# A change to a kernel

A Trainium2 kernel in Tile. Each change is traced through the code before it is run; then its result is given, and at the end why.

## The inputs

From the reference program:

~~~python
kernel_name = 'mk_recurrent_d1_jaxref_r4_7b965c'
~~~

The reference program's inputs, by name, type and shape:

~~~text
L0_attn_x: float32 [4, 1024, 256]
L0_attn_time_mix_k: float32 [256]
L0_attn_time_mix_v: float32 [256]
L0_attn_time_mix_r: float32 [256]
L0_attn_time_decay: float32 [256]
L0_attn_time_first: float32 [256]
L0_attn_Wk: float32 [256, 256]
L0_attn_Wv: float32 [256, 256]
L0_attn_Wr: float32 [256, 256]
L0_attn_Wo: float32 [256, 256]
L0_attn_ln_w: float32 [256]
L0_attn_ln_b: float32 [256]
L0_ffn_router_weight: float32 [8, 256]
L0_ffn_correction_bias: float32 [8]
L0_ffn_w_gate: float32 [8, 256, 128]
L0_ffn_w_up: float32 [8, 256, 128]
L0_ffn_w_down: float32 [8, 128, 256]
L0_ffn_sw_gate: float32 [256, 128]
L0_ffn_sw_up: float32 [256, 128]
L0_ffn_sw_down: float32 [128, 256]
~~~

## The kernel

This version passes the check below.

~~~python
from contextlib import ExitStack
import concourse.bass as bass
import concourse.tile as tile
from concourse import mybir
from concourse.bass import ts
from concourse.masks import make_identity
from concourse._compat import with_exitstack
F32 = mybir.dt.float32
AF = mybir.ActivationFunctionType
ALU = mybir.AluOpType
AX = mybir.AxisListType
EPS = 1e-05
MK, MV, MR, DECAY, FIRST, LNW, LNB = range(7)
@with_exitstack
def rwkv_times_moe_kernel(
    ctx: ExitStack,
    tc: tile.TileContext,
    x: bass.AP,
    vecs: bass.AP,
    WkT: bass.AP,
    WvT: bass.AP,
    WrT: bass.AP,
    WoT: bass.AP,
    routerT: bass.AP,
    correction_bias: bass.AP,
    w_gate: bass.AP,
    w_up: bass.AP,
    w_down: bass.AP,
    sw_gate: bass.AP,
    sw_up: bass.AP,
    sw_down: bass.AP,
    out: bass.AP,
):
    nc = tc.nc
    P = 128
    B, T, C = x.shape
    E, _, I = w_gate.shape
    CC = C // P
    G = 512
    NT = G // P
    GPB = T // G
    NG = B * GPB
    NGRP = 2
    EPG = E // NGRP
    assert C == 2 * P and I == P and EPG == 4 and T % G == 0
    const = ctx.enter_context(tc.tile_pool(name="const", bufs=1))
    wts = ctx.enter_context(tc.tile_pool(name="wts", bufs=1))
    tok = ctx.enter_context(tc.tile_pool(name="tok", bufs=2))
    chan = ctx.enter_context(tc.tile_pool(name="chan", bufs=2))
    ffn = ctx.enter_context(tc.tile_pool(name="ffn", bufs=3))
    small = ctx.enter_context(tc.tile_pool(name="small", bufs=2))
    ps_tr = ctx.enter_context(tc.tile_pool(name="ps_tr", bufs=2, space=bass.MemoryType.PSUM))
    ps_mm = ctx.enter_context(tc.tile_pool(name="ps_mm", bufs=4, space=bass.MemoryType.PSUM))
    ps_dn = ctx.enter_context(tc.tile_pool(name="ps_dn", bufs=2, space=bass.MemoryType.PSUM))
    def load_x(g):
        b, h = divmod(g, GPB)
        xg = tok.tile([P, NT, C], F32, tag="xg", name=f"xg_{g}", bufs=3)
        nc.sync.dma_start(xg, x[b, ts(h, G), :].rearrange("(n p) c -> p n c", p=P))
        return xg
    x_tiles = {0: load_x(0)}
    vec = const.tile([P, CC, 7], F32, tag="vec", name="vec")
    nc.scalar.dma_start(vec, vecs)
    rw = const.tile([P, CC, E], F32, tag="rw", name="rw")
    nc.scalar.dma_start(rw, routerT.rearrange("(c p) e -> p c e", p=P))
    cbias = const.tile([P, E], F32, tag="cbias", name="cbias")
    nc.scalar.dma_start(cbias, correction_bias.partition_broadcast(P))
    ident = const.tile([P, P], F32, tag="ident", name="ident")
    make_identity(nc, ident)
    eps_t = const.tile([P, 1], F32, tag="eps", name="eps")
    nc.gpsimd.memset(eps_t, EPS)
    before = const.tile([P, E, E], F32, tag="before", name="before")
    nc.gpsimd.memset(before, 0.0)
    for e in range(1, E):
        nc.gpsimd.memset(before[:, e, 0:e], 1.0)
    gate_sb, up_sb, down_sb = [], [], []
    def load_expert(n, wg, wu, wd):
        tg = wts.tile([P, CC, I], F32, tag=f"wg{n}", name=f"wg{n}")
        tu = wts.tile([P, CC, I], F32, tag=f"wu{n}", name=f"wu{n}")
        td = wts.tile([P, C], F32, tag=f"wd{n}", name=f"wd{n}")
        nc.gpsimd.dma_start(tg, wg.rearrange("(c p) i -> p c i", p=P))
        nc.gpsimd.dma_start(tu, wu.rearrange("(c p) i -> p c i", p=P))
        nc.gpsimd.dma_start(td, wd)
        gate_sb.append(tg)
        up_sb.append(tu)
        down_sb.append(td)
    def load_square(name, w):
        t = wts.tile([P, CC, C], F32, tag=name, name=name)
        nc.gpsimd.dma_start(t, w.rearrange("(c p) d -> p c d", p=P))
        return t
    load_expert(0, sw_gate, sw_up, sw_down)
    load_expert(1, w_gate[0], w_up[0], w_down[0])
    wk, wv, wr = load_square("wk", WkT), load_square("wv", WvT), load_square("wr", WrT)
    for e in range(1, E):
        load_expert(e + 1, w_gate[e], w_up[e], w_down[e])
        if e == 1:
            wo = load_square("wo", WoT)
    decay = const.tile([P, CC], F32, tag="decay", name="decay")
    first = const.tile([P, CC], F32, tag="first", name="first")
    nc.scalar.activation(first, vec[:, :, FIRST], AF.Exp)
    nc.scalar.activation(decay, vec[:, :, DECAY], AF.Sigmoid)
    state = {}
    def normalize(dst, src, g, which):
        mv = small.tile([P, NT, nc.vector.BN_AGGR_DIM], F32, tag=f"mv{which}", name=f"mv{which}_{g}")
        for n in range(NT):
            st = small.tile([P, nc.vector.BN_STATS_DIM], F32, tag="st", name=f"st{which}_{g}_{n}", bufs=4)
            nc.vector.bn_stats(st, src[:, n, :])
            nc.vector.bn_aggr(mv[:, n, :], st)
        rstd = small.tile([P, NT], F32, tag=f"rstd{which}", name=f"rstd{which}_{g}")
        nc.scalar.activation(rstd, mv[:, :, 1], AF.Sqrt, bias=eps_t)
        nc.vector.reciprocal(rstd, rstd)
        for n in range(NT):
            nc.vector.tensor_scalar(
                dst[:, n, :], src[:, n, :], mv[:, n, 0:1], rstd[:, n : n + 1], ALU.subtract, ALU.mult
            )
    def prep_norm1(g):
        xn = tok.tile([P, NT, C], F32, tag="xn", name=f"xn_{g}")
        normalize(xn, x_tiles[g], g, 1)
        state[g] = {"xn": xn}
    def prep_norm2(g):
        xt = tok.tile([P, NT, C], F32, tag="xt", name=f"xt_{g}")
        normalize(xt, state[g]["xn"], g, 2)
        state[g]["xt"] = xt
    def transposed(src, c, name):
        tr = ps_tr.tile([P, G], F32, tag="tr", name=name)
        for n in range(NT):
            nc.tensor.transpose(tr[:, ts(n, P)], src[:, n, ts(c, P)], ident)
        return tr
    def prep_xnT(g):
        xnT = chan.tile([P, CC, G], F32, tag="xnT", name=f"xnT_{g}")
        for c in range(CC):
            tr = transposed(state[g]["xn"], c, f"trn_{g}_{c}")
            nc.scalar.copy(xnT[:, c, :], tr)
        state[g]["xnT"] = xnT
    def prep_xtT(g):
        xtT = chan.tile([P, CC, G + 1], F32, tag="xtT", name=f"xtT_{g}")
        if g % GPB == 0:
            nc.vector.memset(xtT[:, :, 0:1], 0.0)
        else:
            nc.vector.tensor_copy(xtT[:, :, 0:1], state[g - 1]["xtT"][:, :, G : G + 1])
        for c in range(CC):
            tr = transposed(state[g]["xt"], c, f"trt_{g}_{c}")
            nc.scalar.activation(
                xtT[:, c, 1 : G + 1], tr, AF.Identity,
                bias=vec[:, c, LNB : LNB + 1], scale=vec[:, c, LNW : LNW + 1],
            )
        state[g]["xtT"] = xtT
    def prep_scores(g):
        xnT = state[g]["xnT"]
        lg = ps_tr.tile([P, G], F32, tag="tr", name=f"lg_{g}")
        for n in range(NT):
            for c in range(CC):
                nc.tensor.matmul(
                    lg[:, ts(n, E)], xnT[:, c, ts(n, P)], rw[:, c, :], start=(c == 0), stop=(c == CC - 1)
                )
        sc = small.tile([P, NT, E], F32, tag="sc", name=f"sc_{g}")
        nc.scalar.activation(sc.rearrange("p n e -> p (n e)"), lg[:, : NT * E], AF.Sigmoid)
        state[g]["sc"] = sc
    def prep_route(g):
        sc = state[g]["sc"]
        def st(shape, tag):
            return small.tile([P, *shape], F32, tag=tag, name=f"{tag}_{g}")
        tt = nc.vector.tensor_tensor
        choice = st([NT, E], "choice")
        tt(choice, sc, cbias.unsqueeze(1).to_broadcast([P, NT, E]), ALU.add)
        q = choice.rearrange("p n (g a b) -> p (n g) a b", g=NGRP, a=2)
        hi, lo = st([NT * NGRP, 2], "hi"), st([NT * NGRP, 2], "lo")
        tt(hi, q[:, :, :, 0], q[:, :, :, 1], ALU.max)
        tt(lo, q[:, :, :, 0], q[:, :, :, 1], ALU.min)
        top1, top2, alt = st([NT * NGRP], "top1"), st([NT * NGRP], "top2"), st([NT * NGRP], "alt")
        tt(top1, hi[:, :, 0], hi[:, :, 1], ALU.max)
        tt(top2, hi[:, :, 0], hi[:, :, 1], ALU.min)
        tt(alt, lo[:, :, 0], lo[:, :, 1], ALU.max)
        tt(top2, top2, alt, ALU.max)
        tt(top1, top1, top2, ALU.add)
        gs = top1.rearrange("p (n g) -> p n g", g=NGRP)
        gmask = st([NT, NGRP], "gmask")
        tt(gmask[:, :, 0], gs[:, :, 0], gs[:, :, 1], ALU.is_ge)
        tt(gmask[:, :, 1], gs[:, :, 0], gs[:, :, 1], ALU.is_lt)
        masked = st([NT, E], "masked")
        tt(
            masked.rearrange("p n (g k) -> p n g k", g=NGRP),
            choice.rearrange("p n (g k) -> p n g k", g=NGRP),
            gmask.unsqueeze(3).to_broadcast([P, NT, NGRP, EPG]),
            ALU.mult,
        )
        mine = masked.unsqueeze(3).to_broadcast([P, NT, E, E])
        other = masked.unsqueeze(2).to_broadcast([P, NT, E, E])
        ahead, tied = st([NT, E, E], "ahead"), st([NT, E, E], "tied")
        tt(ahead, other, mine, ALU.is_gt)
        tt(tied, other, mine, ALU.is_equal)
        tt(tied, tied, before.unsqueeze(1).to_broadcast([P, NT, E, E]), ALU.mult)
        tt(ahead, ahead, tied, ALU.add)
        rank = st([NT, E], "rank")
        nc.vector.tensor_reduce(rank, ahead, AX.X, ALU.add)
        w = st([NT, E], "w")
        nc.vector.scalar_tensor_tensor(w, rank, 2.0, sc, ALU.is_lt, ALU.mult)
        den = st([NT], "den")
        nc.vector.tensor_reduce(den, w, AX.X, ALU.add)
        nc.vector.tensor_scalar(den, den, 1e-20, None, ALU.add)
        nc.vector.reciprocal(den, den)
        comb = st([NT, E], "comb")
        tt(comb, w, den.unsqueeze(2).to_broadcast([P, NT, E]), ALU.mult)
        state[g]["comb"] = comb
    PREP = [prep_norm1, prep_norm2, prep_xnT, prep_xtT, prep_scores, prep_route]
    def mix_diff(g):
        xtT = state[g]["xtT"]
        d = chan.tile([P, CC, G], F32, tag="d", name=f"d_{g}")
        nc.gpsimd.tensor_tensor(d, xtT[:, :, 1 : G + 1], xtT[:, :, 0:G], ALU.subtract)
        state[g]["d"] = d
    def mix(g, which):
        xtT, d = state[g]["xtT"], state[g]["d"]
        m = chan.tile([P, CC, G], F32, tag=f"mix{which}", name=f"mix{which}_{g}", bufs=1)
        for c in range(CC):
            nc.vector.scalar_tensor_tensor(
                m[:, c, :], d[:, c, :], vec[:, c, which : which + 1], xtT[:, c, 0:G], ALU.mult, ALU.add
            )
        state[g][which] = m
    def project(w, src, dc, name):
        ps = ps_mm.tile([P, G], F32, tag="mm", name=name)
        for c in range(CC):
            nc.tensor.matmul(ps, w[:, c, ts(dc, P)], src[:, c, :], start=(c == 0), stop=(c == CC - 1))
        return ps
    def recur(g, dc):
        st = state[g]
        if dc == 0:
            st["S"] = chan.tile([P, CC, G], F32, tag="S", name=f"S_{g}")
            st["A"] = chan.tile([P, CC, G], F32, tag="A", name=f"A_{g}")
        k_ps = project(wk, st[MK], dc, f"k_{g}_{dc}")
        r_ps = project(wr, st[MR], dc, f"r_{g}_{dc}")
        v_ps = project(wv, st[MV], dc, f"v_{g}_{dc}")
        r_sb = ffn.tile([P, G], F32, tag="r", name=f"rs_{g}_{dc}", bufs=2)
        nc.scalar.activation(r_sb, r_ps, AF.Sigmoid)
        S, A = st["S"][:, dc, :], st["A"][:, dc, :]
        initial = 0.0 if g % GPB == 0 else state[g - 1]["S"][:, dc, G - 1 : G]
        nc.vector.tensor_tensor_scan(
            S, decay[:, dc : dc + 1].to_broadcast([P, G]), k_ps, initial, ALU.mult, ALU.add
        )
        nc.vector.scalar_tensor_tensor(A, S, first[:, dc : dc + 1], k_ps, ALU.mult, ALU.add)
        nc.vector.tensor_tensor(A, A, v_ps, ALU.mult)
        nc.gpsimd.tensor_tensor(A, A, r_sb, ALU.mult)
    def project_out(g):
        A, xn = state[g]["A"], state[g]["xn"]
        s = tok.tile([P, NT, C], F32, tag="s", name=f"s_{g}")
        for h in range(NT // 2):
            ps = ps_dn.tile([P, 2, C], F32, tag="dn", name=f"y_{g}_{h}")
            for j in range(2):
                for c in range(CC):
                    nc.tensor.matmul(
                        ps[:, j, :], A[:, c, ts(2 * h + j, P)], wo[:, c, :], start=(c == 0), stop=(c == CC - 1)
                    )
            nc.vector.tensor_tensor(s[:, 2 * h : 2 * h + 2, :], ps, xn[:, 2 * h : 2 * h + 2, :], ALU.add)
        state[g]["s"] = s
    def expert_in(g, n):
        xnT = state[g]["xnT"]
        g_ps = ps_mm.tile([P, G], F32, tag="mm", name=f"g_{g}_{n}")
        u_ps = ps_mm.tile([P, G], F32, tag="mm", name=f"u_{g}_{n}")
        for ps, w in ((g_ps, gate_sb[n]), (u_ps, up_sb[n])):
            for c in range(CC):
                nc.tensor.matmul(ps, w[:, c, :], xnT[:, c, :], start=(c == 0), stop=(c == CC - 1))
        sig = ffn.tile([P, G], F32, tag="sig", name=f"sig_{g}_{n}")
        nc.scalar.activation(sig, g_ps, AF.Sigmoid)
        h = ffn.tile([P, G], F32, tag="h", name=f"h_{g}_{n}")
        nc.vector.tensor_tensor(h, sig, g_ps, ALU.mult)
        nc.vector.tensor_tensor(h, h, u_ps, ALU.mult)
        return h
    def expert_out(g, n, h):
        if n == 0:
            state[g]["acc"] = tok.tile([P, NT, C], F32, tag="acc", name=f"acc_{g}")
        acc = state[g]["acc"]
        for half in range(NT // 2):
            ps = ps_dn.tile([P, 2, C], F32, tag="dn", name=f"dn_{g}_{n}_{half}")
            for j in range(2):
                nc.tensor.matmul(ps[:, j, :], h[:, ts(2 * half + j, P)], down_sb[n], start=True, stop=True)
            if n == 0:
                nc.scalar.copy(acc[:, 2 * half : 2 * half + 2, :], ps)
                continue
            comb = state[g]["comb"]
            for j in range(2):
                i = 2 * half + j
                nc.vector.scalar_tensor_tensor(
                    acc[:, i, :], ps[:, j, :], comb[:, i, n - 1 : n], acc[:, i, :], ALU.mult, ALU.add
                )
    def finish(g):
        b, hb = divmod(g, GPB)
        st = state[g]
        acc, s, xg = st["acc"], st["s"], x_tiles.pop(g)
        o = tok.tile([P, NT, C], F32, tag="o", name=f"o_{g}")
        for half in range(NT // 2):
            sl = slice(2 * half, 2 * half + 2)
            nc.scalar.activation(o[:, sl, :], acc[:, sl, :], AF.Sigmoid)
            nc.gpsimd.tensor_tensor(o[:, sl, :], o[:, sl, :], acc[:, sl, :], ALU.mult)
            nc.gpsimd.tensor_tensor(o[:, sl, :], o[:, sl, :], s[:, sl, :], ALU.mult)
            nc.gpsimd.tensor_tensor(o[:, sl, :], o[:, sl, :], xg[:, sl, :], ALU.add)
            nc.sync.dma_start(
                out[b, hb * G + half * (G // 2) : hb * G + (half + 1) * (G // 2), :].rearrange(
                    "(n p) c -> p n c", p=P
                ),
                o[:, sl, :],
            )
    for step in PREP:
        step(0)
    if NG > 1:
        x_tiles[1] = load_x(1)
    for g in range(NG):
        if g + 2 < NG:
            x_tiles[g + 2] = load_x(g + 2)
        mix_diff(g)
        nxt = g + 1 if g + 1 < NG else None
        def prep(i):
            return [(PREP[i], (nxt,))] if nxt is not None else []
        between = {
            0: [(mix, (g, MK)), (mix, (g, MR))],
            1: [(mix, (g, MV)), *prep(0)],
            2: [(recur, (g, 0))],
            3: prep(1),
            4: [(recur, (g, 1))],
            5: prep(2),
            6: [(project_out, (g,)), *prep(3)],
            7: prep(4),
            8: prep(5),
        }
        pending = None
        for n in range(E + 1):
            h = expert_in(g, n)
            if pending is not None:
                expert_out(g, *pending)
            pending = (n, h)
            for fn, args in between.get(n, []):
                fn(*args)
        expert_out(g, *pending)
        finish(g)
        state.pop(g - 1, None)
_VECS = ["time_mix_k", "time_mix_v", "time_mix_r", "time_decay", "time_first", "ln_w", "ln_b"]
def kernel(**inputs):
    import numpy as _np
    import concourse.bacc as _bacc
    import concourse.tile as _tile
    from concourse import mybir as _mybir
    from concourse.bass_utils import run_bass_kernel_spmd as _run
    a = {k: _np.asarray(v) for k, v in inputs.items()}
    vecs = _np.stack([a["L0_attn_" + n] for n in _VECS]).reshape(len(_VECS), -1, 128).transpose(2, 1, 0)
    ins = {
        "x": a["L0_attn_x"],
        "vecs": vecs,
        "WkT": a["L0_attn_Wk"].T,
        "WvT": a["L0_attn_Wv"].T,
        "WrT": a["L0_attn_Wr"].T,
        "WoT": a["L0_attn_Wo"].T,
        "routerT": a["L0_ffn_router_weight"].T,
        "correction_bias": a["L0_ffn_correction_bias"],
        "w_gate": a["L0_ffn_w_gate"],
        "w_up": a["L0_ffn_w_up"],
        "w_down": a["L0_ffn_w_down"],
        "sw_gate": a["L0_ffn_sw_gate"],
        "sw_up": a["L0_ffn_sw_up"],
        "sw_down": a["L0_ffn_sw_down"],
    }
    nc = _bacc.Bacc("TRN2", target_bir_lowering=False, num_devices=1)
    arrays, args = {}, []
    for name, v in ins.items():
        v = _np.ascontiguousarray(v)
        arrays[f"in_{name}"] = v
        args.append(nc.dram_tensor(f"in_{name}", v.shape, _mybir.dt.from_np(v.dtype), kind="ExternalInput").ap())
    shape = a["L0_attn_x"].shape
    args.append(nc.dram_tensor("out_0", shape, _mybir.dt.float32, kind="ExternalOutput").ap())
    with _tile.TileContext(nc) as tc:
        rwkv_times_moe_kernel(tc, *args)
    r = _run(nc, [arrays], core_ids=[0])
    return r.results[0]["out_0"]
~~~

## The check

Each version is built for the chip and then run in the instruction-level simulator with its race detector on. The run must end, and the outputs must be finite and agree with the reference within bounds. A version can fail by a data race, a semaphore race, a deadlock, NaN or inf, wrong values, a read of memory that it has not written, or a refusal by the build. The simulator fills memory that was never written with NaN and refuses most reads of bytes that still belong to an earlier tile. Tile gives a tile its slot at its first write; tiles of one tag take their slots in the order in which the code first writes them, while other ready work may be reordered; a deadlock over slots is found when the kernel is built.

## Change 1, to the kernel above

~~~diff
--- before.py
+++ after.py
@@ -2,15 +2,18 @@
 import concourse.bass as bass
 import concourse.tile as tile
 from concourse import mybir
-from concourse.bass import ts
+from concourse.bass import ds, ts
 from concourse.masks import make_identity
 from concourse._compat import with_exitstack
 F32 = mybir.dt.float32
+I32 = mybir.dt.int32
 AF = mybir.ActivationFunctionType
 ALU = mybir.AluOpType
 AX = mybir.AxisListType
+ENG = mybir.EngineType
 EPS = 1e-05
 MK, MV, MR, DECAY, FIRST, LNW, LNB = range(7)
+LOW = -1e30
 @with_exitstack
 def rwkv_times_moe_kernel(
     ctx: ExitStack,
@@ -42,22 +45,39 @@
     NG = B * GPB
     NGRP = 2
     EPG = E // NGRP
-    assert C == 2 * P and I == P and EPG == 4 and T % G == 0
+    K = 2
+    BT = T // P
+    NH = 2
+    BPH = B // NH
+    HTOK = BPH * T
+    REG = HTOK + P
+    NTILE = HTOK * K // P + E - 1
+    NROW = E * REG + E * P
+    NVAL = NTILE + 1
+    assert C == 2 * P and I == P and EPG == 4 and T % G == 0 and GPB == 2 and B % NH == 0
     const = ctx.enter_context(tc.tile_pool(name="const", bufs=1))
     wts = ctx.enter_context(tc.tile_pool(name="wts", bufs=1))
+    keep = ctx.enter_context(tc.tile_pool(name="keep", bufs=1))
     tok = ctx.enter_context(tc.tile_pool(name="tok", bufs=2))
     chan = ctx.enter_context(tc.tile_pool(name="chan", bufs=2))
-    ffn = ctx.enter_context(tc.tile_pool(name="ffn", bufs=3))
-    small = ctx.enter_context(tc.tile_pool(name="small", bufs=2))
+    ffn = ctx.enter_context(tc.tile_pool(name="ffn", bufs=2))
+    exp = ctx.enter_context(tc.tile_pool(name="exp", bufs=3))
+    small = ctx.enter_context(tc.tile_pool(name="small", bufs=1))
     ps_tr = ctx.enter_context(tc.tile_pool(name="ps_tr", bufs=2, space=bass.MemoryType.PSUM))
     ps_mm = ctx.enter_context(tc.tile_pool(name="ps_mm", bufs=4, space=bass.MemoryType.PSUM))
     ps_dn = ctx.enter_context(tc.tile_pool(name="ps_dn", bufs=2, space=bass.MemoryType.PSUM))
-    def load_x(g):
+    dram = ctx.enter_context(tc.tile_pool(name="dram", bufs=1, space=bass.MemoryType.DRAM))
+    xs = [dram.tile([NROW, C], F32, tag=f"xs{h}", name=f"xs{h}") for h in range(NH)]
+    ys = [dram.tile([NROW, C], F32, tag=f"ys{h}", name=f"ys{h}") for h in range(NH)]
+    def apart(inst, group):
+        tc.declare_no_dep(inst.ins, group=group, reason="rows of their own")
+        tc.add_to_no_dep_group(group, inst.ins)
+    def load_x(g, name, bufs=3):
         b, h = divmod(g, GPB)
-        xg = tok.tile([P, NT, C], F32, tag="xg", name=f"xg_{g}", bufs=3)
+        xg = tok.tile([P, NT, C], F32, tag="xg", name=f"{name}_{g}", bufs=bufs)
         nc.sync.dma_start(xg, x[b, ts(h, G), :].rearrange("(n p) c -> p n c", p=P))
         return xg
-    x_tiles = {0: load_x(0)}
+    x_tiles = {g: load_x(g, "xg") for g in range(2)}
     vec = const.tile([P, CC, 7], F32, tag="vec", name="vec")
     nc.scalar.dma_start(vec, vecs)
     rw = const.tile([P, CC, E], F32, tag="rw", name="rw")
@@ -68,58 +88,81 @@
     make_identity(nc, ident)
     eps_t = const.tile([P, 1], F32, tag="eps", name="eps")
     nc.gpsimd.memset(eps_t, EPS)
-    before = const.tile([P, E, E], F32, tag="before", name="before")
-    nc.gpsimd.memset(before, 0.0)
-    for e in range(1, E):
-        nc.gpsimd.memset(before[:, e, 0:e], 1.0)
-    gate_sb, up_sb, down_sb = [], [], []
-    def load_expert(n, wg, wu, wd):
-        tg = wts.tile([P, CC, I], F32, tag=f"wg{n}", name=f"wg{n}")
-        tu = wts.tile([P, CC, I], F32, tag=f"wu{n}", name=f"wu{n}")
-        td = wts.tile([P, C], F32, tag=f"wd{n}", name=f"wd{n}")
-        nc.gpsimd.dma_start(tg, wg.rearrange("(c p) i -> p c i", p=P))
-        nc.gpsimd.dma_start(tu, wu.rearrange("(c p) i -> p c i", p=P))
+    ones = const.tile([P, P], F32, tag="ones", name="ones")
+    nc.gpsimd.memset(ones, 1.0)
+    notyet = const.tile([P, P], F32, tag="notyet", name="notyet")
+    nc.gpsimd.memset(notyet, -1.0)
+    nc.gpsimd.affine_select(
+        out=notyet, in_=notyet, pattern=[[-1, P]], compare_op=ALU.is_ge, fill=0.0, base=0, channel_multiplier=1
+    )
+    rev = const.tile([P, E], F32, tag="rev", name="rev")
+    ebase = const.tile([P, E], F32, tag="ebase", name="ebase")
+    for e in range(E):
+        nc.gpsimd.memset(rev[:, e : e + 1], float(E - e))
+        nc.gpsimd.memset(ebase[:, e : e + 1], float(e * REG))
+    goes_on = const.tile([P, E, BT], F32, tag="goes_on", name="goes_on")
+    nc.gpsimd.memset(goes_on, 1.0)
+    nc.gpsimd.memset(goes_on[:, :, 0:1], 0.0)
+    steps_i = const.tile([P, NVAL], I32, tag="steps_i", name="steps_i")
+    nc.gpsimd.iota(steps_i, pattern=[[P, NVAL]], base=0, channel_multiplier=0)
+    steps = const.tile([P, NVAL], F32, tag="steps", name="steps")
+    nc.gpsimd.tensor_copy(steps, steps_i)
+    zeros = const.tile([P, C], F32, tag="zeros", name="zeros")
+    nc.gpsimd.memset(zeros, 0.0)
+    def load_ffn(name, wg, wu, wd):
+        tg = wts.tile([P, CC, 2 * I], F32, tag=f"wgu{name}", name=f"wgu{name}")
+        td = wts.tile([P, C], F32, tag=f"wd{name}", name=f"wd{name}")
+        nc.gpsimd.dma_start(tg[:, :, 0:I], wg.rearrange("(c p) i -> p c i", p=P))
+        nc.gpsimd.dma_start(tg[:, :, I : 2 * I], wu.rearrange("(c p) i -> p c i", p=P))
         nc.gpsimd.dma_start(td, wd)
-        gate_sb.append(tg)
-        up_sb.append(tu)
-        down_sb.append(td)
+        return tg, td
     def load_square(name, w):
         t = wts.tile([P, CC, C], F32, tag=name, name=name)
         nc.gpsimd.dma_start(t, w.rearrange("(c p) d -> p c d", p=P))
         return t
-    load_expert(0, sw_gate, sw_up, sw_down)
-    load_expert(1, w_gate[0], w_up[0], w_down[0])
+    wgu_s, wd_s = load_ffn("s", sw_gate, sw_up, sw_down)
     wk, wv, wr = load_square("wk", WkT), load_square("wv", WvT), load_square("wr", WrT)
-    for e in range(1, E):
-        load_expert(e + 1, w_gate[e], w_up[e], w_down[e])
-        if e == 1:
-            wo = load_square("wo", WoT)
+    wo = load_square("wo", WoT)
+    wgu = wts.tile([P, E, CC, 2 * I], F32, tag="wgu", name="wgu")
+    wd = wts.tile([P, E, C], F32, tag="wd", name="wd")
+    for e in range(E):
+        nc.sync.dma_start(wgu[:, e, :, 0:I], w_gate[e].rearrange("(c p) i -> p c i", p=P))
+        nc.sync.dma_start(wgu[:, e, :, I : 2 * I], w_up[e].rearrange("(c p) i -> p c i", p=P))
+        nc.sync.dma_start(wd[:, e, :], w_down[e])
+    for h in range(NH):
+        for t in range(E):
+            z = nc.sync.dma_start(xs[h][E * REG + t * P : E * REG + (t + 1) * P, :], zeros)
+            apart(z, f"xs{h}")
     decay = const.tile([P, CC], F32, tag="decay", name="decay")
     first = const.tile([P, CC], F32, tag="first", name="first")
     nc.scalar.activation(first, vec[:, :, FIRST], AF.Exp)
     nc.scalar.activation(decay, vec[:, :, DECAY], AF.Sigmoid)
-    state = {}
-    def normalize(dst, src, g, which):
-        mv = small.tile([P, NT, nc.vector.BN_AGGR_DIM], F32, tag=f"mv{which}", name=f"mv{which}_{g}")
-        for n in range(NT):
-            st = small.tile([P, nc.vector.BN_STATS_DIM], F32, tag="st", name=f"st{which}_{g}_{n}", bufs=4)
-            nc.vector.bn_stats(st, src[:, n, :])
-            nc.vector.bn_aggr(mv[:, n, :], st)
-        rstd = small.tile([P, NT], F32, tag=f"rstd{which}", name=f"rstd{which}_{g}")
+    state = {g: {} for g in range(NG)}
+    tt = nc.vector.tensor_tensor
+    def normalize(pairs, which):
+        n_all = len(pairs) * NT
+        key = f"{which}_{pairs[0][2]}"
+        mv = small.tile([P, n_all, nc.vector.BN_AGGR_DIM], F32, tag=f"mv{which}", name=f"mv{key}")
+        for i, (_, src, _) in enumerate(pairs):
+            for n in range(NT):
+                st = small.tile([P, nc.vector.BN_STATS_DIM], F32, tag="st", name=f"st{key}_{i}_{n}", bufs=4)
+                nc.vector.bn_stats(st, src[:, n, :])
+                nc.vector.bn_aggr(mv[:, i * NT + n, :], st)
+        rstd = small.tile([P, n_all], F32, tag=f"rstd{which}", name=f"rstd{key}")
         nc.scalar.activation(rstd, mv[:, :, 1], AF.Sqrt, bias=eps_t)
         nc.vector.reciprocal(rstd, rstd)
-        for n in range(NT):
-            nc.vector.tensor_scalar(
-                dst[:, n, :], src[:, n, :], mv[:, n, 0:1], rstd[:, n : n + 1], ALU.subtract, ALU.mult
-            )
-    def prep_norm1(g):
-        xn = tok.tile([P, NT, C], F32, tag="xn", name=f"xn_{g}")
-        normalize(xn, x_tiles[g], g, 1)
-        state[g] = {"xn": xn}
-    def prep_norm2(g):
-        xt = tok.tile([P, NT, C], F32, tag="xt", name=f"xt_{g}")
-        normalize(xt, state[g]["xn"], g, 2)
-        state[g]["xt"] = xt
+        for i, (dst, src, _) in enumerate(pairs):
+            for n in range(NT):
+                j = i * NT + n
+                nc.vector.tensor_scalar(
+                    dst[:, n, :], src[:, n, :], mv[:, j, 0:1], rstd[:, j : j + 1], ALU.subtract, ALU.mult
+                )
+    def prep_norm(groups):
+        for g in groups:
+            state[g]["xn"] = keep.tile([P, NT, C], F32, tag=f"xn{g}", name=f"xn_{g}")
+            state[g]["xt"] = x_tiles.pop(g)
+        normalize([(state[g]["xn"], state[g]["xt"], g) for g in groups], 1)
+        normalize([(state[g]["xt"], state[g]["xn"], g) for g in groups], 2)
     def transposed(src, c, name):
         tr = ps_tr.tile([P, G], F32, tag="tr", name=name)
         for n in range(NT):
@@ -128,83 +171,246 @@
     def prep_xnT(g):
         xnT = chan.tile([P, CC, G], F32, tag="xnT", name=f"xnT_{g}")
         for c in range(CC):
-            tr = transposed(state[g]["xn"], c, f"trn_{g}_{c}")
-            nc.scalar.copy(xnT[:, c, :], tr)
+            nc.scalar.copy(xnT[:, c, :], transposed(state[g]["xn"], c, f"trn_{g}_{c}"))
         state[g]["xnT"] = xnT
     def prep_xtT(g):
-        xtT = chan.tile([P, CC, G + 1], F32, tag="xtT", name=f"xtT_{g}")
+        xtT = chan.tile([P, CC, G + 1], F32, tag="xtT", name=f"xtT_{g}", bufs=3)
         if g % GPB == 0:
             nc.vector.memset(xtT[:, :, 0:1], 0.0)
         else:
             nc.vector.tensor_copy(xtT[:, :, 0:1], state[g - 1]["xtT"][:, :, G : G + 1])
         for c in range(CC):
-            tr = transposed(state[g]["xt"], c, f"trt_{g}_{c}")
+            tr = transposed(state[g].get("xt"), c, f"trt_{g}_{c}")
             nc.scalar.activation(
                 xtT[:, c, 1 : G + 1], tr, AF.Identity,
                 bias=vec[:, c, LNB : LNB + 1], scale=vec[:, c, LNW : LNW + 1],
             )
         state[g]["xtT"] = xtT
-    def prep_scores(g):
-        xnT = state[g]["xnT"]
-        lg = ps_tr.tile([P, G], F32, tag="tr", name=f"lg_{g}")
-        for n in range(NT):
+    def prep(g):
+        prep_xnT(g)
+        prep_xtT(g)
+    carry = {}
+    route_of = {}
+    def scores(b):
+        lg = ps_tr.tile([P, G], F32, tag="tr", name=f"lg_{b}")
+        for n in range(BT):
+            xnT = state[b * GPB + n // NT]["xnT"]
             for c in range(CC):
                 nc.tensor.matmul(
-                    lg[:, ts(n, E)], xnT[:, c, ts(n, P)], rw[:, c, :], start=(c == 0), stop=(c == CC - 1)
+                    lg[:, ts(n, E)], xnT[:, c, ts(n % NT, P)], rw[:, c, :], start=(c == 0), stop=(c == CC - 1)
                 )
-        sc = small.tile([P, NT, E], F32, tag="sc", name=f"sc_{g}")
-        nc.scalar.activation(sc.rearrange("p n e -> p (n e)"), lg[:, : NT * E], AF.Sigmoid)
-        state[g]["sc"] = sc
-    def prep_route(g):
-        sc = state[g]["sc"]
-        def st(shape, tag):
-            return small.tile([P, *shape], F32, tag=tag, name=f"{tag}_{g}")
-        tt = nc.vector.tensor_tensor
-        choice = st([NT, E], "choice")
-        tt(choice, sc, cbias.unsqueeze(1).to_broadcast([P, NT, E]), ALU.add)
+        sc = small.tile([P, BT, E], F32, tag="sc", name=f"sc_{b}")
+        nc.scalar.activation(sc.rearrange("p n e -> p (n e)"), lg[:, : BT * E], AF.Sigmoid)
+        return sc
+    def route(b):
+        sc = scores(b)
+        h = b // BPH
+        def st(shape, tag, dtype=F32):
+            return small.tile([P, *shape], dtype, tag=tag, name=f"{tag}_{b}")
+        def per_expert(v):
+            return v.unsqueeze(1).to_broadcast([P, BT, E])
+        def per_token(v):
+            return v.unsqueeze(2).to_broadcast([P, BT, E])
+        choice = st([BT, E], "choice")
+        tt(choice, sc, per_expert(cbias), ALU.add)
         q = choice.rearrange("p n (g a b) -> p (n g) a b", g=NGRP, a=2)
-        hi, lo = st([NT * NGRP, 2], "hi"), st([NT * NGRP, 2], "lo")
+        hi, lo = st([BT * NGRP, 2], "hi"), st([BT * NGRP, 2], "lo")
         tt(hi, q[:, :, :, 0], q[:, :, :, 1], ALU.max)
         tt(lo, q[:, :, :, 0], q[:, :, :, 1], ALU.min)
-        top1, top2, alt = st([NT * NGRP], "top1"), st([NT * NGRP], "top2"), st([NT * NGRP], "alt")
+        top1, top2, alt = st([BT * NGRP], "top1"), st([BT * NGRP], "top2"), st([BT * NGRP], "alt")
         tt(top1, hi[:, :, 0], hi[:, :, 1], ALU.max)
         tt(top2, hi[:, :, 0], hi[:, :, 1], ALU.min)
         tt(alt, lo[:, :, 0], lo[:, :, 1], ALU.max)
         tt(top2, top2, alt, ALU.max)
         tt(top1, top1, top2, ALU.add)
         gs = top1.rearrange("p (n g) -> p n g", g=NGRP)
-        gmask = st([NT, NGRP], "gmask")
+        gmask = st([BT, NGRP], "gmask")
         tt(gmask[:, :, 0], gs[:, :, 0], gs[:, :, 1], ALU.is_ge)
         tt(gmask[:, :, 1], gs[:, :, 0], gs[:, :, 1], ALU.is_lt)
-        masked = st([NT, E], "masked")
+        masked = st([BT, E], "masked")
         tt(
             masked.rearrange("p n (g k) -> p n g k", g=NGRP),
             choice.rearrange("p n (g k) -> p n g k", g=NGRP),
-            gmask.unsqueeze(3).to_broadcast([P, NT, NGRP, EPG]),
+            gmask.unsqueeze(3).to_broadcast([P, BT, NGRP, EPG]),
             ALU.mult,
         )
-        mine = masked.unsqueeze(3).to_broadcast([P, NT, E, E])
-        other = masked.unsqueeze(2).to_broadcast([P, NT, E, E])
-        ahead, tied = st([NT, E, E], "ahead"), st([NT, E, E], "tied")
-        tt(ahead, other, mine, ALU.is_gt)
-        tt(tied, other, mine, ALU.is_equal)
-        tt(tied, tied, before.unsqueeze(1).to_broadcast([P, NT, E, E]), ALU.mult)
-        tt(ahead, ahead, tied, ALU.add)
-        rank = st([NT, E], "rank")
-        nc.vector.tensor_reduce(rank, ahead, AX.X, ALU.add)
-        w = st([NT, E], "w")
-        nc.vector.scalar_tensor_tensor(w, rank, 2.0, sc, ALU.is_lt, ALU.mult)
-        den = st([NT], "den")
-        nc.vector.tensor_reduce(den, w, AX.X, ALU.add)
+        hot = st([K, BT, E], "hot")
+        best = st([K, BT], "best")
+        cand = st([BT, E], "cand")
+        place = st([BT], "place")
+        for k in range(K):
+            nc.vector.tensor_reduce(best[:, k, :], masked, AX.X, ALU.max)
+            tt(cand, masked, per_token(best[:, k, :]), ALU.is_equal)
+            tt(cand, cand, per_expert(rev), ALU.mult)
+            nc.vector.tensor_reduce(place, cand, AX.X, ALU.max)
+            tt(hot[:, k], cand, per_token(place), ALU.is_equal)
+            if k == 0:
+                nc.vector.scalar_tensor_tensor(masked, hot[:, 0], LOW, masked, ALU.mult, ALU.add)
+        sel = st([E, BT], "sel")
+        tt(sel.rearrange("p e n -> p n e"), hot[:, 0], hot[:, 1], ALU.add)
+        upto = keep.tile([P, E, BT], F32, tag=f"upto{b}", name=f"upto_{b}")
+        nc.vector.tensor_tensor_scan(
+            upto.rearrange("p e n -> p (e n)"), goes_on.rearrange("p e n -> p (e n)"),
+            sel.rearrange("p e n -> p (e n)"), 0.0, ALU.mult, ALU.add,
+        )
+        if b % BPH:
+            run = carry[b - 1][:, :, BT - 1 : BT].to_broadcast([P, E, BT])
+            tt(upto, upto, run, ALU.add)
+        carry[b] = upto
+        pos = ps_tr.tile([P, G], F32, tag="tr", name=f"pos_{b}")
+        pos_en = pos[:, : E * BT]
+        nc.tensor.matmul(pos_en, notyet, sel.rearrange("p e n -> p (e n)"), start=True, stop=False)
+        nc.tensor.matmul(pos_en, ones, upto.rearrange("p e n -> p (e n)"), start=False, stop=True)
+        row = st([E, BT], "row")
+        tt(row, pos_en.rearrange("p (e n) -> p e n", e=E), ebase.unsqueeze(2).to_broadcast([P, E, BT]), ALU.add)
+        both = st([2, K, BT, E], "both")
+        hot_n = hot.rearrange("p k n e -> p k n e")
+        for k in range(K):
+            tt(both[:, 0, k], hot[:, k], row.rearrange("p e n -> p n e"), ALU.mult)
+        tt(both[:, 1], hot_n, sc.unsqueeze(1).to_broadcast([P, K, BT, E]), ALU.mult)
+        got = st([2, K * BT], "got")
+        nc.vector.tensor_reduce(got, both.rearrange("p w k n e -> p w (k n) e"), AX.X, ALU.add)
+        idx = keep.tile([P, K, BT], I32, tag=f"idx{b}", name=f"idx_{b}")
+        nc.vector.tensor_copy(idx.rearrange("p k n -> p (k n)"), got[:, 0, :])
+        w = got[:, 1, :].rearrange("p (k n) -> p k n", k=K)
+        den = st([BT], "den")
+        tt(den, w[:, 0], w[:, 1], ALU.add)
         nc.vector.tensor_scalar(den, den, 1e-20, None, ALU.add)
         nc.vector.reciprocal(den, den)
-        comb = st([NT, E], "comb")
-        tt(comb, w, den.unsqueeze(2).to_broadcast([P, NT, E]), ALU.mult)
-        state[g]["comb"] = comb
-    PREP = [prep_norm1, prep_norm2, prep_xnT, prep_xtT, prep_scores, prep_route]
+        wt = keep.tile([P, K, BT], F32, tag=f"wt{b}", name=f"wt_{b}")
+        tt(wt, w, den.unsqueeze(1).to_broadcast([P, K, BT]), ALU.mult)
+        route_of[b] = idx, wt
+        for n in range(BT):
+            xn = state[b * GPB + n // NT]["xn"]
+            for k in range(K):
+                put = nc.gpsimd.indirect_dma_start(
+                    out=xs[h][:, :], out_offset=bass.IndirectOffsetOnAxis(ap=idx[:, k, n : n + 1], axis=0),
+                    in_=xn[:, n % NT, :], in_offset=None,
+                )
+                apart(put, f"xs{h}")
+    tiles_of = {}
+    def plan(h):
+        cnt = ps_tr.tile([P, G], F32, tag="tr", name=f"cnt_{h}")
+        last = carry[h * BPH + BPH - 1]
+        nc.tensor.matmul(cnt[:, :E], ones, last[:, :, BT - 1], start=True, stop=True)
+        def st(shape, tag, dtype=F32):
+            return small.tile([1, *shape], dtype, tag=tag, name=f"{tag}_{h}")
+        n128 = st([E], "n128")
+        ends = st([E], "ends")
+        more = st([E, HTOK // P], "more")
+        tt(
+            more, cnt[0:1, :E].unsqueeze(2).to_broadcast([1, E, HTOK // P]),
+            steps[0:1, : HTOK // P].unsqueeze(1).to_broadcast([1, E, HTOK // P]), ALU.is_gt,
+        )
+        nc.vector.tensor_reduce(n128, more, AX.X, ALU.add)
+        nc.vector.tensor_scalar(n128, n128, float(P), None, ALU.mult)
+        nc.vector.tensor_tensor_scan(ends, ones[0:1, :E], n128, 0.0, ALU.mult, ALU.add)
+        past = st([2, NVAL, E], "past")
+        bc = ends.unsqueeze(1).to_broadcast([1, NVAL, E])
+        tt(past[:, 0], bc, steps[0:1].unsqueeze(2).to_broadcast([1, NVAL, E]), ALU.is_le)
+        tt(past[:, 1], past[:, 0], bc, ALU.mult)
+        which, start = st([NVAL], "which"), st([NVAL], "start")
+        nc.vector.tensor_reduce(which, past[:, 0], AX.X, ALU.add)
+        nc.vector.tensor_reduce(start, past[:, 1], AX.X, ALU.max)
+        vals = keep.tile([1, 2 * NVAL + E], I32, tag=f"vals{h}", name=f"vals_{h}")
+        tt(start, steps[0:1], start, ALU.subtract)
+        nc.vector.scalar_tensor_tensor(vals[:, 0:NVAL], which, float(REG), start, ALU.mult, ALU.add)
+        nc.vector.tensor_scalar(vals[:, NVAL : 2 * NVAL], which, float(E - 1), None, ALU.min)
+        tt(vals[:, 2 * NVAL :], cnt[0:1, :E], ebase[0:1], ALU.add)
+        _, behind = nc.values_load_multi_w_load_instructions(
+            vals[0:1, 2 * NVAL :], engines=[ENG.SP], min_val=0, max_val=E * REG - P,
+            skip_runtime_bounds_check_because="e * REG plus a count of at most REG - 128",
+        )
+        for e in range(E):
+            z = nc.sync.dma_start(xs[h][ds(behind[e], P), :], zeros)
+            apart(z, f"xs{h}")
+        tiles_of[h] = vals
+    NLOAD = 8
+    regs = {}
+    def tile_values(h, t):
+        part = t // NLOAD
+        if (h, part) not in regs:
+            vals, lo = tiles_of[h], part * NLOAD
+            _, rows = nc.values_load_multi_w_load_instructions(
+                vals[0:1, lo : lo + NLOAD], engines=[ENG.SP], min_val=0, max_val=NROW - P,
+                skip_runtime_bounds_check_because="a tile of a region, or of the zero rows behind them",
+            )
+            _, who = nc.values_load_multi_w_load_instructions(
+                vals[0:1, NVAL + lo : NVAL + lo + NLOAD], engines=[ENG.PE], min_val=0, max_val=E - 1,
+                skip_runtime_bounds_check_because="a count of experts, at most E - 1 by its min",
+            )
+            regs[h, part] = rows, who
+        rows, who = regs[h, part]
+        return rows[t % NLOAD], who[t % NLOAD]
+    pairs = {}
+    def n_tiles(u):
+        return min(2, NTILE - 2 * u)
+    def tile_load(h, u):
+        xe = exp.tile([P, 2, C], F32, tag="xe", name=f"xe_{h}_{u}", bufs=3)
+        for j in range(n_tiles(u)):
+            row, _ = tile_values(h, 2 * u + j)
+            nc.sync.dma_start(xe[:, j, :], xs[h][ds(row, P), :])
+        pairs[h, u] = {"xe": xe}
+    def tile_turn(h, u):
+        p, n = pairs[h, u], n_tiles(u)
+        tr = ps_tr.tile([P, CC, 2, P], F32, tag="tr", name=f"tre_{h}_{u}")
+        for c in range(CC):
+            for j in range(n):
+                nc.tensor.transpose(tr[:, c, j, :], p["xe"][:, j, ts(c, P)], ident)
+        p["xeT"] = exp.tile([P, CC, 2, P], F32, tag="xeT", name=f"xeT_{h}_{u}", bufs=2)
+        nc.vector.tensor_copy(p["xeT"][:, :, :n], tr[:, :, :n])
+    def tile_in(h, u):
+        p, n = pairs[h, u], n_tiles(u)
+        gu = ps_mm.tile([P, 2, 2 * I], F32, tag="mm", name=f"gu_{h}_{u}")
+        for j in range(n):
+            _, e = tile_values(h, 2 * u + j)
+            for c in range(CC):
+                nc.tensor.matmul(
+                    gu[:, j, :], p["xeT"][:, c, j, :], wgu[:, e, c, :], start=(c == 0), stop=(c == CC - 1)
+                )
+        act = exp.tile([P, 2, I], F32, tag="act", name=f"act_{h}_{u}", bufs=2)
+        nc.scalar.activation(act[:, :n], gu[:, :n, 0:I], AF.Silu)
+        tt(act[:, :n], act[:, :n], gu[:, :n, I : 2 * I], ALU.mult)
+        p["act"] = act
+    def tile_back(h, u):
+        p, n = pairs[h, u], n_tiles(u)
+        tr = ps_tr.tile([P, 2, P], F32, tag="tr", name=f"trh_{h}_{u}")
+        for j in range(n):
+            nc.tensor.transpose(tr[:, j, :], p["act"][:, j, :], ident)
+        p["hT"] = exp.tile([P, 2, P], F32, tag="hT", name=f"hT_{h}_{u}", bufs=2)
+        nc.scalar.copy(p["hT"][:, :n], tr[:, :n])
+    def tile_out(h, u):
+        p, n = pairs[h, u], n_tiles(u)
+        y = ps_dn.tile([P, 2, C], F32, tag="dn", name=f"ye_{h}_{u}")
+        rows = []
+        for j in range(n):
+            row, e = tile_values(h, 2 * u + j)
+            rows.append(row)
+            nc.tensor.matmul(y[:, j, :], p["hT"][:, j, :], wd[:, e, :], start=True, stop=True)
+        ye = exp.tile([P, 2, C], F32, tag="ye", name=f"yes_{h}_{u}", bufs=2)
+        nc.scalar.copy(ye[:, :n], y[:, :n])
+        for j, row in enumerate(rows):
+            put = nc.sync.dma_start(ys[h][ds(row, P), :], ye[:, j, :])
+            apart(put, f"ys{h}")
+        del pairs[h, u]
+    NPAIR = (NTILE + 1) // 2
+    def tile_steps(h):
+        for u in range(-3, NPAIR + 2):
+            def step(u=u):
+                if 0 <= u + 3 < NPAIR:
+                    tile_load(h, u + 3)
+                if 0 <= u < NPAIR:
+                    tile_in(h, u)
+                if 0 <= u - 1 < NPAIR:
+                    tile_back(h, u - 1)
+                if 0 <= u + 1 < NPAIR:
+                    tile_turn(h, u + 1)
+                if 0 <= u - 2 < NPAIR:
+                    tile_out(h, u - 2)
+            yield step
     def mix_diff(g):
         xtT = state[g]["xtT"]
-        d = chan.tile([P, CC, G], F32, tag="d", name=f"d_{g}")
+        d = chan.tile([P, CC, G], F32, tag="d", name=f"d_{g}", bufs=1)
         nc.gpsimd.tensor_tensor(d, xtT[:, :, 1 : G + 1], xtT[:, :, 0:G], ALU.subtract)
         state[g]["d"] = d
     def mix(g, which):
@@ -215,6 +421,10 @@
                 m[:, c, :], d[:, c, :], vec[:, c, which : which + 1], xtT[:, c, 0:G], ALU.mult, ALU.add
             )
         state[g][which] = m
+    def mixes(g):
+        mix_diff(g)
+        for which in (MK, MR, MV):
+            mix(g, which)
     def project(w, src, dc, name):
         ps = ps_mm.tile([P, G], F32, tag="mm", name=name)
         for c in range(CC):
@@ -223,24 +433,25 @@
     def recur(g, dc):
         st = state[g]
         if dc == 0:
-            st["S"] = chan.tile([P, CC, G], F32, tag="S", name=f"S_{g}")
-            st["A"] = chan.tile([P, CC, G], F32, tag="A", name=f"A_{g}")
+            st["S"] = chan.tile([P, CC, G], F32, tag="S", name=f"S_{g}", bufs=1)
+            st["last"] = small.tile([P, CC], F32, tag="last", name=f"last_{g}", bufs=2)
+            st["A"] = chan.tile([P, CC, G], F32, tag="A", name=f"A_{g}", bufs=1)
         k_ps = project(wk, st[MK], dc, f"k_{g}_{dc}")
         r_ps = project(wr, st[MR], dc, f"r_{g}_{dc}")
         v_ps = project(wv, st[MV], dc, f"v_{g}_{dc}")
         r_sb = ffn.tile([P, G], F32, tag="r", name=f"rs_{g}_{dc}", bufs=2)
         nc.scalar.activation(r_sb, r_ps, AF.Sigmoid)
         S, A = st["S"][:, dc, :], st["A"][:, dc, :]
-        initial = 0.0 if g % GPB == 0 else state[g - 1]["S"][:, dc, G - 1 : G]
+        initial = 0.0 if g % GPB == 0 else state[g - 1]["last"][:, dc : dc + 1]
         nc.vector.tensor_tensor_scan(
             S, decay[:, dc : dc + 1].to_broadcast([P, G]), k_ps, initial, ALU.mult, ALU.add
         )
+        nc.vector.tensor_copy(st["last"][:, dc : dc + 1], S[:, G - 1 : G])
         nc.vector.scalar_tensor_tensor(A, S, first[:, dc : dc + 1], k_ps, ALU.mult, ALU.add)
-        nc.vector.tensor_tensor(A, A, v_ps, ALU.mult)
+        tt(A, A, v_ps, ALU.mult)
         nc.gpsimd.tensor_tensor(A, A, r_sb, ALU.mult)
     def project_out(g):
         A, xn = state[g]["A"], state[g]["xn"]
-        s = tok.tile([P, NT, C], F32, tag="s", name=f"s_{g}")
         for h in range(NT // 2):
             ps = ps_dn.tile([P, 2, C], F32, tag="dn", name=f"y_{g}_{h}")
             for j in range(2):
@@ -248,88 +459,97 @@
                     nc.tensor.matmul(
                         ps[:, j, :], A[:, c, ts(2 * h + j, P)], wo[:, c, :], start=(c == 0), stop=(c == CC - 1)
                     )
-            nc.vector.tensor_tensor(s[:, 2 * h : 2 * h + 2, :], ps, xn[:, 2 * h : 2 * h + 2, :], ALU.add)
-        state[g]["s"] = s
-    def expert_in(g, n):
+            tt(xn[:, 2 * h : 2 * h + 2, :], ps, xn[:, 2 * h : 2 * h + 2, :], ALU.add)
+    def rwkv_steps(g):
+        return [lambda: mixes(g), lambda: recur(g, 0), lambda: recur(g, 1), lambda: project_out(g)]
+    def shared_in(g):
         xnT = state[g]["xnT"]
-        g_ps = ps_mm.tile([P, G], F32, tag="mm", name=f"g_{g}_{n}")
-        u_ps = ps_mm.tile([P, G], F32, tag="mm", name=f"u_{g}_{n}")
-        for ps, w in ((g_ps, gate_sb[n]), (u_ps, up_sb[n])):
+        ps = []
+        for i in range(2):
+            p = ps_mm.tile([P, G], F32, tag="mm", name=f"sh{i}_{g}")
             for c in range(CC):
-                nc.tensor.matmul(ps, w[:, c, :], xnT[:, c, :], start=(c == 0), stop=(c == CC - 1))
-        sig = ffn.tile([P, G], F32, tag="sig", name=f"sig_{g}_{n}")
-        nc.scalar.activation(sig, g_ps, AF.Sigmoid)
-        h = ffn.tile([P, G], F32, tag="h", name=f"h_{g}_{n}")
-        nc.vector.tensor_tensor(h, sig, g_ps, ALU.mult)
-        nc.vector.tensor_tensor(h, h, u_ps, ALU.mult)
-        return h
-    def expert_out(g, n, h):
-        if n == 0:
-            state[g]["acc"] = tok.tile([P, NT, C], F32, tag="acc", name=f"acc_{g}")
-        acc = state[g]["acc"]
+                nc.tensor.matmul(p, wgu_s[:, c, ts(i, I)], xnT[:, c, :], start=(c == 0), stop=(c == CC - 1))
+            ps.append(p)
+        hs = ffn.tile([P, G], F32, tag="hs", name=f"hs_{g}")
+        nc.scalar.activation(hs, ps[0], AF.Silu)
+        tt(hs, hs, ps[1], ALU.mult)
+        state[g]["hs"] = hs
+    def shared_out(g):
+        hs = state[g]["hs"]
+        acc = keep.tile([P, NT, C], F32, tag=f"acc{g}", name=f"acc_{g}")
         for half in range(NT // 2):
-            ps = ps_dn.tile([P, 2, C], F32, tag="dn", name=f"dn_{g}_{n}_{half}")
+            ps = ps_dn.tile([P, 2, C], F32, tag="dn", name=f"dn_{g}_{half}")
             for j in range(2):
-                nc.tensor.matmul(ps[:, j, :], h[:, ts(2 * half + j, P)], down_sb[n], start=True, stop=True)
-            if n == 0:
-                nc.scalar.copy(acc[:, 2 * half : 2 * half + 2, :], ps)
-                continue
-            comb = state[g]["comb"]
-            for j in range(2):
-                i = 2 * half + j
+                nc.tensor.matmul(ps[:, j, :], hs[:, ts(2 * half + j, P)], wd_s, start=True, stop=True)
+            nc.scalar.copy(acc[:, 2 * half : 2 * half + 2, :], ps)
+        state[g]["acc"] = acc
+    def final(g, half):
+        b, hb = divmod(g, GPB)
+        idx, wt = route_of[b]
+        st = state[g]
+        acc, s = st["acc"], st["xn"]
+        sl = slice(2 * half, 2 * half + 2)
+        rows = slice(hb * G + half * (G // 2), hb * G + (half + 1) * (G // 2))
+        xg = tok.tile([P, 2, C], F32, tag="xf", name=f"xf_{g}_{half}", bufs=2)
+        nc.sync.dma_start(xg, x[b, rows, :].rearrange("(n p) c -> p n c", p=P))
+        for j in range(2):
+            i = 2 * half + j
+            n = hb * NT + i
+            for k in range(K):
+                got = exp.tile([P, C], F32, tag="got", name=f"got_{g}_{i}_{k}", bufs=4)
+                nc.gpsimd.indirect_dma_start(
+                    out=got[:, :], out_offset=None, in_=ys[b // BPH][:, :],
+                    in_offset=bass.IndirectOffsetOnAxis(ap=idx[:, k, n : n + 1], axis=0),
+                )
                 nc.vector.scalar_tensor_tensor(
-                    acc[:, i, :], ps[:, j, :], comb[:, i, n - 1 : n], acc[:, i, :], ALU.mult, ALU.add
+                    acc[:, i, :], got, wt[:, k, n : n + 1], acc[:, i, :], ALU.mult, ALU.add
                 )
-    def finish(g):
-        b, hb = divmod(g, GPB)
-        st = state[g]
-        acc, s, xg = st["acc"], st["s"], x_tiles.pop(g)
-        o = tok.tile([P, NT, C], F32, tag="o", name=f"o_{g}")
-        for half in range(NT // 2):
-            sl = slice(2 * half, 2 * half + 2)
-            nc.scalar.activation(o[:, sl, :], acc[:, sl, :], AF.Sigmoid)
-            nc.gpsimd.tensor_tensor(o[:, sl, :], o[:, sl, :], acc[:, sl, :], ALU.mult)
-            nc.gpsimd.tensor_tensor(o[:, sl, :], o[:, sl, :], s[:, sl, :], ALU.mult)
-            nc.gpsimd.tensor_tensor(o[:, sl, :], o[:, sl, :], xg[:, sl, :], ALU.add)
-            nc.sync.dma_start(
-                out[b, hb * G + half * (G // 2) : hb * G + (half + 1) * (G // 2), :].rearrange(
-                    "(n p) c -> p n c", p=P
-                ),
-                o[:, sl, :],
-            )
-    for step in PREP:
-        step(0)
-    if NG > 1:
-        x_tiles[1] = load_x(1)
-    for g in range(NG):
-        if g + 2 < NG:
-            x_tiles[g + 2] = load_x(g + 2)
-        mix_diff(g)
-        nxt = g + 1 if g + 1 < NG else None
-        def prep(i):
-            return [(PREP[i], (nxt,))] if nxt is not None else []
-        between = {
-            0: [(mix, (g, MK)), (mix, (g, MR))],
-            1: [(mix, (g, MV)), *prep(0)],
-            2: [(recur, (g, 0))],
-            3: prep(1),
-            4: [(recur, (g, 1))],
-            5: prep(2),
-            6: [(project_out, (g,)), *prep(3)],
-            7: prep(4),
-            8: prep(5),
-        }
-        pending = None
-        for n in range(E + 1):
-            h = expert_in(g, n)
-            if pending is not None:
-                expert_out(g, *pending)
-            pending = (n, h)
-            for fn, args in between.get(n, []):
-                fn(*args)
-        expert_out(g, *pending)
-        finish(g)
-        state.pop(g - 1, None)
+        o = tok.tile([P, 2, C], F32, tag="o", name=f"o_{g}_{half}")
+        nc.scalar.activation(o, acc[:, sl, :], AF.Silu)
+        tt(o, o, s[:, sl, :], ALU.mult)
+        tt(o, o, xg, ALU.add)
+        nc.sync.dma_start(out[b, rows, :].rearrange("(n p) c -> p n c", p=P), o)
+    def finals(groups):
+        return [lambda g=g, i=i: final(g, i) for g in groups for i in range(NT // 2)]
+    def woven(*streams):
+        order = sorted(
+            ((i + 0.5) / len(s), n, i) for n, s in enumerate(streams) for i in range(len(s))
+        )
+        for _, n, i in order:
+            streams[n][i]()
+    def load_later(*groups):
+        for g in groups:
+            x_tiles[g] = load_x(g, "xg")
+    def shared_steps(g):
+        return [lambda: shared_in(g), lambda: shared_out(g)]
+    prep_norm([0])
+    prep_norm([1])
+    load_later(2, 3)
+    prep(0)
+    prep(1)
+    route(0)
+    for f in shared_steps(0) + shared_steps(1):
+        f()
+    prep_norm([2, 3])
+    load_later(4, 5)
+    for f in rwkv_steps(0):
+        f()
+    prep(2)
+    prep(3)
+    route(1)
+    plan(0)
+    for f in shared_steps(2) + shared_steps(3) + rwkv_steps(1) + rwkv_steps(2):
+        f()
+    woven(
+        list(tile_steps(0)),
+        [lambda: prep_norm([4, 5]), lambda: load_later(6, 7), lambda: prep(4), lambda: prep(5), lambda: route(2)]
+        + shared_steps(4) + shared_steps(5)
+        + [lambda: prep_norm([6, 7]), lambda: prep(6), lambda: prep(7), lambda: route(3), lambda: plan(1)]
+        + shared_steps(6) + shared_steps(7) + rwkv_steps(3) + rwkv_steps(4),
+    )
+    woven(list(tile_steps(1)), finals(range(4)), rwkv_steps(5))
+    woven(rwkv_steps(6) + rwkv_steps(7), finals(range(4, 6)))
+    woven(finals(range(6, 8)))
 _VECS = ["time_mix_k", "time_mix_v", "time_mix_r", "time_decay", "time_first", "ln_w", "ln_b"]
 def kernel(**inputs):
     import numpy as _np
~~~

### Trace

1. Hunks in order.
- Header: `ds`, `I32`, `ENG`, `LOW` are added.
- Pools: `keep`, `exp` and `dram` are new; `small` becomes bufs=1 and `ffn` 2; `xs`/`ys` are DRAM tiles; `apart` waives dependencies between listed writers.
- Constants: `notyet`, `ones`, `rev`, `ebase`, `goes_on`, `steps`, `zeros`. Expert weights are packed in `wgu`, `wd`.
- The second norm writes its result back into the `xg` tiles (3 slots); `xtT` gets bufs=3.
- Routing now gives indices and scatters rows to `xs`; `plan` makes tile tables; `tile_*` runs experts with register-indexed weights.
- `d`, `S`, `A` drop to bufs=1; `last` carries the scan state.
- `final` gathers from `ys`. The driver becomes `woven` streams.

2. Sizes. The eight groups used give NG=8 with GPB=2, so T=1024, B=4, E=8, C=256. Then HTOK=2048, REG=2176, NTILE=32+7=39, NVAL=40, NROW=17408+1024=18432, NPAIR=20.

3. Does SBUF hold it? Bytes per partition, padded to 32: const 3456; wts 35840; keep 67776 (`xn` 32768, `acc` 32768, the rest 2240); tok 20480; chan 45152 (`xnT` 8192, `xtT` 3×4128, `d` 4096, mixes 12288, `S`+`A` 8192); ffn 8192; exp 22528; small 7680. The sum is 211104 against about 208 KiB (the usable size the Trainium skill's SBUF page gives). It fits by about 1,700 bytes. PSUM: 2+4+2 tiles of one bank each, eight banks.

4. Are positions right? `notyet[q,p]` is -1 for q>=p. `upto` includes block n, so the sum over partitions minus q>=p leaves an exclusive rank. `goes_on` resets the scan at n=0 of each expert. The second batch of a half adds `carry[b - 1]`. The pair of matmuls to `pos` is one group, start then accumulate. Top-2: `rev` makes the lowest index win a tie, as `before` did, and `LOW` removes the first pick. These values are right.

5. Are all `xs` rows read also written? A region's last tile reaches at most cnt+127; `behind[e]` zeroes cnt..cnt+127. An idle tile has which=8 and row 17408+128j, j<=6, inside the eight zero blocks. The fortieth entry gives 18304=NROW-P, inside the bound. Real rows, padding rows and tail rows are disjoint, so the waiver among writers covers disjoint bytes. Whether the detector sees an indirect write as rows or as the whole `xs[h][:, :]` is not in the printed lines. `ys` rows gathered are all rows of used tiles, and the gathers are not in the waiver group.

6. New operands: GpSimd touches no PSUM (its compute is on `d`, `xtT`, `A`, `r_sb`, constants). In `plan`, `more` reads `cnt` as its one PSUM input; `row` reads PSUM plus SBUF `ebase`. `tt(vals[:, 2 * NVAL :], cnt..., ebase...)` likewise. These close.

7. Tag `xg`, 3 slots: load 3 waits for tile 0, whose last reader is `prep_xtT(0)`. That work needs nothing of tile 3. Load 5 waits for `prep(2)` and load 7 for `prep(4)`, both free of those loads. No cycle.

8. Tag `xtT`, 3 slots. Readers of `xtT_g` are `prep_xtT(g+1)` within a batch and `mixes(g)`. Tiles 0, 1, 2 take the slots. Tile 3 needs `mixes(0)`, which is before `prep(2)`. Tile 4 needs `mixes(1)` and tile 5 `mixes(2)`, both before the first weave. Tile 6 needs `mixes(3)`, and tile 7 needs `mixes(4)`. Both stand after `prep(7)` in the second stream. Can they run early?

9. Positions in the weave. Stream one has 25 steps (u=-3..21), keys (i+0.5)/25. Stream two has 26 entries: prep(6) is 10, prep(7) is 11, route(3) 12, plan(1) 13, shared 14-17, mixes(3) 18, recur(3,0) 19, recur(3,1) 20, project_out(3) 21, mixes(4) 22. So prep(7) has key 0.442, recur(3,0) 0.750, mixes(4) 0.865. Tile steps i=11 to 18 (u=8..15) lie between prep(7) and recur(3,0).

10. Tile 6: `mixes(3)` needs the `d` slot (freed by the mixes of group 2) and `mix` slots (bufs=1, freed by `recur(2, ...)`, emitted before the weave). Nothing blocked stands in its way, so it can be reordered ahead, and `xtT_3` is released. Tile 6 gets its slot.

11. Tile 7: `xtT_4`, `xtT_5`, `xtT_6` hold the three slots. `xtT_4` is freed only after `mixes(4)`. `mix(4, MK)` writes a tile of tag `mix0` with `bufs=1`, so it needs that of group 3 released, which means both `project(wk, st[MK], ...)` of recur(3,0) and recur(3,1) have read it. Those write `k_3_0` and `k_3_1` in tag `mm`.

12. What precedes `k_3_0` in tag `mm`? `gu_0_9`, from tile_in(0,9) at i=12, key 0.500. Its operand `xeT` for u=9 comes from `tre_0_9`, written in tag `tr` at i=11, key 0.460, after prep(7).

13. What precedes `tre_0_9` in tag `tr`? `trt_7_0` and `trt_7_1` of `prep_xtT(7)`. The pool has two slots. Each is read only by `nc.scalar.activation(xtT[:, c, 1 : G + 1], tr, ...)`, which writes `xtT_7`, a tile with no slot: even its first write, the `tensor_copy` of column 0, waits. So both PSUM slots stay held and `tre_0_9` cannot take one.

14. The ring closes: `xtT_7` waits for `mixes(4)`, that for `recur(3, ...)`, that for `k_3_0` behind `gu_0_9`, that for `tre_0_9`, that for the release of `trt_7_*`, and those for `xtT_7`. Could reordering break it? The two order links are within tags `mm` and `tr`, where first writes keep code order. No other `xtT` tile is free sooner: tile 5 needs `mixes(5)` in the next weave, tile 6 `mixes(6)` later still.

15. Other tags: `xnT_7` needs `xnT_5`, freed by route(2) and shared_in(5), both earlier. `S`, `A`, `last` add no ring before this one.

16. Weighing: space is tight but fits, and routing and row coverage hold. The open point is how the waived scatters look to the race detector, but that could only arise when a built program runs. The slot ring among `xtT`, `tr`, `mm` and `mix0` holds on every schedule and would be found during the build. The forecast is a deadlock.

Verdict before the run: it deadlocks (chance of passing: 12 in 100).

### Result

The version deadlocked.

~~~text
DeadlockException: Deadlock detected!
Tile xf_1_0_2800 (needed by I-2801, InstDMACopy from kernel.py::494) is waiting for a slot of tag 'xf' of pool 'tok' (bufs=2); all of that tag's slots are held by xf_0_0_2560, xf_0_1_2683.
Tile mix0_4_2430 (needed by I-2431, InstTensorScalarPtr from kernel.py::420) is waiting for a slot of tag 'mix0' of pool 'chan' (bufs=1); all of that tag's slots are held by mix0_3_2261.
Tile mix2_4_2433 (needed by I-2434, InstTensorScalarPtr from kernel.py::420) is waiting for a slot of tag 'mix2' of pool 'chan' (bufs=1); all of that tag's slots are held by mix2_3_2264.
Tile mix1_4_2436 (needed by I-2437, InstTensorScalarPtr from kernel.py::420) is waiting for a slot of tag 'mix1' of pool 'chan' (bufs=1); all of that tag's slots are held by mix1_3_2267.
Tile d_5_2597 (needed by I-2598, InstTensorTensor from kernel.py::414) is waiting for a slot of tag 'd' of pool 'chan' (bufs=1); all of that tag's slots are held by d_4_2428.
Tile xtT_7_1760 (needed by I-1761, InstTensorCopy from kernel.py::181) is waiting for a slot of tag 'xtT' of pool 'chan' (bufs=3); all of that tag's slots are held by xtT_4_1146, xtT_5_1183, xtT_6_1703.
Tile xe_0_12_1929 (needed by I-1964, InstDMACopy from kernel.py::352) is waiting for a slot of tag 'xe' of pool 'exp' (bufs=3); all of that tag's slots are held by xe_0_10_1717, xe_0_11_1774, xe_0_9_1660.
Tile trh_0_7_1785 (needed by I-1786, InstMatmult from kernel.py::379) is waiting for a slot of tag 'tr' of pool 'ps_tr' (bufs=2); all of that tag's slots are held by trt_7_0_1762, trt_7_1_1768.
If the tiles on a line above must be live at the same time, raise bufs= for their tag or give some of them another tag.
  line 586, in kernel: with _tile.TileContext(nc) as tc:
~~~

## Trying a fix

Steps 8 to 14 found it: `xtT_7` waits on `xtT_4`, `mix0_4` on `mix0_3`, and `trt_7_0`, `trt_7_1` hold `tr` against `trh_0_7`. A repair must emit `mixes(4)` before `prep(7)`; a fourth 4128-byte `xtT` slot exceeds step 3's spare bytes, about 1,700.

~~~diff
--- before.py
+++ after.py
@@ -544,7 +544,7 @@
         list(tile_steps(0)),
         [lambda: prep_norm([4, 5]), lambda: load_later(6, 7), lambda: prep(4), lambda: prep(5), lambda: route(2)]
-        + shared_steps(4) + shared_steps(5)
+        + shared_steps(4) + shared_steps(5) + rwkv_steps(3) + rwkv_steps(4)
         + [lambda: prep_norm([6, 7]), lambda: prep(6), lambda: prep(7), lambda: route(3), lambda: plan(1)]
-        + shared_steps(6) + shared_steps(7) + rwkv_steps(3) + rwkv_steps(4),
+        + shared_steps(6) + shared_steps(7),
     )
     woven(list(tile_steps(1)), finals(range(4)), rwkv_steps(5))
~~~

The second stream now puts `mixes(3)` at entry 13-4=9 and `mixes(4)` at 13, ahead of `prep(7)` at 19, so each `xtT` slot is freed by earlier code. `project_out(4)` still follows `route(2)`, which scatters `xn_4`. No space is added. The later tags also find their slots freed by code emitted before them. What remains is a fault that the deadlock hid: the waived scatters in the race detector, or register use. A pass is likely. Chance of passing: 79 in 100.

The patched version passed the check.

The run confirms that the ring is gone and that no second fault stops the check; the patched version was not run on a chip. The patch cures the fault and keeps the change whole. It gives up preparing groups 6 and 7 ahead of the RWKV work of groups 3 and 4. "A repair must emit `mixes(4)` before `prep(7)`" is too strong: `hs` with one buffer and `got` with three would free 3072 bytes, enough with the about 1,700 spare for a fourth slot. Moving `recur(4, ...)` and `project_out(4)` was not needed for the ring.

## Why change 1 failed

The deciding rule is the check's statement: tiles of one tag are first written in the order in which the code writes them. Reordering of other ready work therefore cannot pass the links inside a tag.

In the kernel before the change, `mix_diff(g)` and the three `mix` calls stand before `prep_xtT` of the next group. The reader that frees a slot was thus always written ahead of the next tile, and two `xtT` slots were enough.

On a chip. The build stops while the instructions are being ordered, so no program exists and nothing reaches a chip.

The trace in hindsight. Steps 11 to 14 decided it, by the true cause. One detail of step 13 is false: "What precedes `tre_0_9` in tag `tr`? `trt_7_0` and `trt_7_1`". In the step u=8, `tile_back(h, u - 1)` comes before `tile_turn(h, u + 1)`, so `trh_0_7` stands between them. The ring is unchanged.

The recount confirms 211104 bytes, 25 and 26 stream entries, and keys 0.442, 0.750 and 0.865. The open doubt of steps 5 and 16, how the detector sees the waived scatters, is answered as far as the check goes: the patched version keeps `route` and `apart` as they were and passed with the race detector on.

To carry over. When a driver is changed to run preparation several groups ahead, check for each small-`bufs` tag that the last reader of the tile holding the slot is written before the next tile of that tag. If it is written later, follow its own slots through every tag shared with the woven stream.
